# A change to a kernel

A Trainium2 kernel in raw Bass. Each change is traced through the code before it is run; then its result is given, and at the end why.

## The inputs

From the reference program:

~~~python
kernel_name = 'mk_cond_resid_d2_seqx_r4_1578d0'
~~~

The reference program's inputs, by name, type and shape:

~~~text
x: float32 [8, 256, 1024]
condB_coeff: float32 [8]
itok_B_0_23: int32 [8]
mask_Bx4096x4096_ik1: int32 [8, 1024, 1024]
L0_cond_W: float32 [1024, 1024]
L0_cond_b: float32 [1024]
L1_cond_W: float32 [1024, 1024]
L1_cond_b: float32 [1024]
L1_cond_lora_As: float32 [32, 1024, 16]
L1_cond_lora_Bs: float32 [32, 16, 1024]
~~~

## The kernel

This version passes the check below. Lines that stand in the diff are not repeated here, as marked.

~~~python
from contextlib import ExitStack
import concourse.bass as bass
from concourse import mybir
ALU = mybir.AluOpType
ACT = mybir.ActivationFunctionType
F32 = mybir.dt.float32
F32R = mybir.dt.float32r
I32 = mybir.dt.int32
P = 128
BANK = 512
RING = 4
SCALING = 2.0
def cond_residual_two_layers(nc, x, coeff, slot_ids, mask, w0, b0, w1, b1, lora_a, lora_b, out):
    NB, T, D = x.shape
    SLOTS, _, R = lora_a.shape
    KT = D // P
    ST = T // P
# ... lines 18 to 29 stand in the diff
        def sem(name):
            return ctx.enter_context(nc.semaphore(name))
        ident = sb("ident", [P, P], F32)
        coeff_all = sb("coeff_all", [P, NB], F32)
        coeff_pairs = sb("coeff_pairs", [P, NB, 2], F32)
        coeff_now = sb("coeff_now", [P, 2], F32)
        ids = sb("ids", [1, NB], I32)
        b0_rows = sb("b0_rows", [KT, P], F32)
# ... lines 38 to 45 stand in the diff
        wc_lo = sb("wc_lo", [P, RING, D], F32R)
        x_rows = sb("x_rows", [P, ST, D], F32)
        x_hi = sb("x_hi", [P, KT, T], F32R)
        x_lo = sb("x_lo", [P, KT, T], F32R)
# ... lines 50 to 63 stand in the diff
        x_part_in = [sem(f"x_part_in{g}") for g in range(XG)]
        x_in = sem("x_in")
        w0_in = [sem(f"w0_in{k}") for k in range(KT)]
# ... lines 67 to 73 stand in the diff
        b1_done = sem("b1_done")
        ones_done = sem("ones_done")
        diag_done = sem("diag_done")
        lora_hi_done = sem("lora_hi_done")
        lora_lo_done = sem("lora_lo_done")
        b0_ps = sem("b0_ps")
        b0_done = sem("b0_done")
        wt_ps = sem("wt_ps")
        w0_left = sem("w0_left")
        w0_right = sem("w0_right")
        w1_hi_done = sem("w1_hi_done")
        w1_lo_done = sem("w1_lo_done")
        xt_ps = sem("xt_ps")
        x_hi_done = sem("x_hi_done")
        x_lo_done = sem("x_lo_done")
        coeff_set = sem("coeff_set")
        signed_done = sem("signed_done")
        sum_done = sem("sum_done")
        wc_hi_done = sem("wc_hi_done")
        wc_lo_done = sem("wc_lo_done")
        block_used = sem("block_used")
        y_full = sem("y_full")
        y_hi_done = sem("y_hi_done")
        y_lo_done = sem("y_lo_done")
# ... lines 98 to 123 stand in the diff
            if isinstance(b, int) and b < 0:
                return
            if k == KT - 1:
                eng.wait_ge(y_full, XG * b + XG)
            else:
                eng.wait_ge(block_used, (KT - 1) * b + k + 1)
        block = ctx.enter_context(nc.Block())
        @block.sync
        def _(sp):
            def load_x(b):
                need(sp, xt_ps, XG * b)
                sp.dma_start(x_rows[:], x_v[bass.ds(b, 1)].rearrange("a p s d -> (a p) s d")).then_inc(x_in, 16)
            def load_mask(b, k):
                need(sp, wc_lo_done, KT * b + k - RING + 1)
                sp.dma_start(masks[:, k % RING, :],
                             mask_v[bass.ds(b, 1), k].rearrange("a p o -> (a p) o")).then_inc(mask_in[k % RING], 16)
            def load_w0(k):
                need(sp, wt_ps, 2 * (k // 2 * 2 - 4))
                sp.dma_start(w0_blocks[k], w0_v[k]).then_inc(w0_in[k], 16)
            def load_w1(c):
                sp.wait_ge(wt_ps, 4 * (c + 2))
# ... lines 145 to 153 stand in the diff
            for g in range(XG):
                sp.dma_start(x_rows[:, :, g * XC:(g + 1) * XC],
                             x_v[0][:, :, g * XC:(g + 1) * XC]).then_inc(x_part_in[g], 16)
# ... lines 157 to 167 stand in the diff
            load_w1(1)
            load_mask(1, 0)
            sp.wait_ge(ids_in, 16)
            load_lora(0)
            load_x(1)
            load_w1(2)
            load_mask(1, 1)
            load_w1(3)
            for k in range(2, KT):
                load_mask(1, k)
            with sp.Fori(1, NB - 1) as b:
                load_lora(b)
                load_x(b + 1)
                for k in range(KT):
                    load_mask(b + 1, k)
            load_lora(NB - 1)
        @block.gpsimd
        def _(pool):
            pool.memset(ident[:], 0.0).then_inc(ident_zero, 1)
            pool.wait_ge(ident_zero, 1)
            pool.affine_select(out=ident[:], in_=ident[:], compare_op=ALU.not_equal, fill=1.0, base=0,
                               pattern=[[-1, P]], channel_multiplier=1).then_inc(ident_done, 1)
            pool.wait_ge(consts_in, 32)
            pool.tensor_scalar(coeff_pairs[:, :, 0], coeff_all[:], 2.0, None, ALU.mult).then_inc(pairs_done, 1)
            pool.tensor_scalar(coeff_pairs[:, :, 1], coeff_all[:], -1.0, None, ALU.mult).then_inc(pairs_done, 1)
            pool.wait_ge(ident_done, 1)
            for k in range(KT):
                pool.wait_ge(w0_in[k], 16)
                blk = w0_blocks[k][:, k, :]
                pool.tensor_tensor(blk, blk, ident[:], ALU.add).then_inc(diag_done, 1)
            pool.wait_ge(diag_done, KT)
            pool.wait_ge(b1_in, 32)
            pool.tensor_copy(b_stack[LR:KS, :], b_raw[LR:KS, :]).then_inc(b1_done, 1)
            pool.wait_ge(b1_done, 1)
            pool.tensor_tensor(b_stack[LR:KS, :], b_raw[LR:KS, :], b_stack[LR:KS, :].bitcast(F32),
                               ALU.subtract).then_inc(b1_done, 1)
            pool.wait_ge(b1_done, 2)
            pool.tensor_copy(b_stack[LR:LR + 1, :], b_raw[LR:LR + 1, :]).then_inc(b1_done, 1)
            pool.wait_ge(b1_done, 3)
            for c in (0, 3):
                pool.wait_ge(w1_in[c], 16)
                for n in range(4):
# ... lines 210 to 222 stand in the diff
        def _(pe):
            def weight_group(j):
                if j < WG:
                    k, h = divmod(j, 2)
                    src = [w0_blocks[k][:, 4 * h + n, :] for n in range(4)]
                    if h == 0:
                        pe.wait_ge(w0_in[k], 16)
                        pe.wait_ge(diag_done, k + 1)
                else:
                    c, g = divmod(j - WG, 4)
                    src = [w1_chunks[c][:, n, g * P:(g + 1) * P] for n in range(4)]
                    if g == 0:
                        pe.wait_ge(w1_in[c], 16)
                        pe.wait_ge(diag_done, KT + (4, 4, 4, 8)[c])
                bank = weight_bank(j)
                if j < WG + 2:
                    need(pe, (w0_left, w0_right)[j % 2], j // 2)
                elif j < WG + 4:
                    pe.wait_ge(x_lo_done, XG)
                elif WG + KT <= j < WG + KT + 4:
                    pe.wait_ge(y_lo_done, PAIR * (j - WG - KT + 1))
                else:
                    pe.wait_ge(w1_lo_done, j - WG - 3)
# ... lines 246 to 272 stand in the diff
                for o in range(KT):
                    acc = y_ps[o // PAIR][:, (o % PAIR) * T:(o % PAIR + 1) * T]
                    for n, (w, xs) in enumerate(((wc_hi, x_hi), (wc_hi, x_lo), (wc_lo, x_hi))):
                        ins = pe.matmul(acc, w[:, k % RING, o * P:(o + 1) * P], xs[:, k, :],
                                        start=(k == 0 and o % PAIR == 0 and n == 0),
                                        stop=(k == KT - 1 and n == 2), skip_group_check=True)
                    if k == KT - 1 and o % PAIR == PAIR - 1:
# ... lines 280 to 355 stand in the diff
            batch(0, first=True)
            with pe.Fori(1, NB - 1) as b:
                batch(b)
            batch(NB - 1, last=True)
        @block.scalar
        def _(act):
            def set_coeff(b):
                need(act, signed_done, KT * b)
                act.activation(coeff_now[:], coeff_pairs[:, bass.ds(b, 1), :].rearrange("p a n -> p (a n)"),
                               ACT.Copy).then_inc(coeff_set, 1)
                act.wait_ge(coeff_set, b + 1)
            def signed_mask(b, k):
                act.wait_ge(mask_in[k % RING], 16 * (2 * b + k // RING + 1))
                act.activation(sums[:, k % RING, :], masks[:, k % RING, :], ACT.Identity,
                               bias=coeff_now[:, 1:2], scale=coeff_now[:, 0:1]).then_inc(signed_done, 1)
            def weights_high(b, k):
                act.wait_ge(sum_done, KT * b + k + 1)
                block_read(act, b, k - RING)
                act.activation(wc_hi[:, k % RING, :], sums[:, k % RING, :], ACT.Copy).then_inc(wc_hi_done, 1)
            def step(b, k, more=True, first=False):
                if first and k == 0:
                    weights_high(b, k)
                if k < KT - 1:
                    signed_mask(b, k + 1)
                elif more:
                    set_coeff(b + 1)
                    signed_mask(b + 1, 0)
                if not (first and k == 0):
# ... lines 384 to 390 stand in the diff
                act.activation(w0_t[:, k, 0:BANK], weight_bank(2 * k)[:], ACT.Copy).then_inc(w0_left, 1)
# ... lines 392 to 421 stand in the diff
                    step(b, k, not last and not first, first)
                    if first and k < 2:
                        x_high(0, k + 2)
                    if first and k < KT - 2:
                        w0_left_copy(k + 2)
                    if first and k >= KT - 2:
                        for j in range(4 * k - 8, 4 * k - 4):
# ... lines 429 to 469 stand in the diff
            for j in range(2):
                act.dma_start(b_raw[LR + j:LR + j + 1, :], b1.rearrange("(a n) -> a n", a=1)).then_inc(b1_in, 16)
            x_high(0, 0)
            act.wait_ge(pairs_done, 2)
            set_coeff(0)
            signed_mask(0, 0)
            w0_left_copy(0)
            x_high(0, 1)
            w0_left_copy(1)
            act.wait_ge(b0_ps, 1)
            act.activation(b0_cols[:], y_ps[0][:, 0:KT], ACT.Copy).then_inc(b0_done, 1)
            act.wait_ge(b0_done, 1)
            batch(0, first=True)
# ... lines 483 to 490 stand in the diff
                dve.wait_ge(signed_done, KT * b + k + 1)
                if isinstance(b, int) and b == 0:
                    dve.wait_ge(w0_left, k + 1)
                    dve.wait_ge(w0_right, k + 1)
                dve.tensor_tensor(sums[:, k % RING, :], sums[:, k % RING, :], w0_t[:, k, :],
                                  ALU.add).then_inc(sum_done, 1)
            def weights_low(b, k):
                dve.wait_ge(wc_hi_done, KT * b + k + 1)
                dve.wait_ge(sum_done, KT * b + k + 1)
                dve.tensor_tensor(wc_lo[:, k % RING, :], sums[:, k % RING, :],
                                  wc_hi[:, k % RING, :].bitcast(F32), ALU.subtract).then_inc(wc_lo_done, 1)
            def step(b, k, more=True, first=False):
                if first and k == 0:
                    weights_low(b, k)
                if k < KT - 1:
                    weights_sum(b, k + 1)
                elif more:
                    weights_sum(b + 1, 0)
                if not (first and k == 0):
                    weights_low(b, k)
            def w0_right_copy(k):
                dve.wait_ge(wt_ps, 2 * k + 2)
                dve.tensor_copy(w0_t[:, k, BANK:D], weight_bank(2 * k + 1)[:]).then_inc(w0_right, 1)
# ... lines 514 to 527 stand in the diff
                for o in range(PAIR * g, PAIR * (g + 1)):
# ... lines 529 to 539 stand in the diff
                    if first and k < 2:
                        x_low(0, k + 2)
                    if first and k < KT - 2:
                        w0_right_copy(k + 2)
                    if first and k >= KT - 2:
                        for j in range(4 * k - 8, 4 * k - 4):
                            w1_low(j)
                for g in range(XG):
                    y_low(b, g)
# ... lines 549 to 573 stand in the diff
            x_low(0, 1)
            w0_right_copy(1)
            dve.wait_ge(b0_done, 1)
            batch(0, first=True)
            with dve.Fori(1, NB - 1) as b:
                batch(b)
            batch(NB - 1, last=True)
def kernel(x, condB_coeff, itok_B_0_23, mask_Bx4096x4096_ik1, L0_cond_W, L0_cond_b, L1_cond_W, L1_cond_b,
           L1_cond_lora_As, L1_cond_lora_Bs):
    import numpy as np
    import concourse.bacc as bacc
    from concourse.bass_utils import run_bass_kernel_spmd
    nc = bacc.Bacc("TRN2", target_bir_lowering=False, num_devices=1, dynamic_dma_scratch_size=1024)
    given = {"x": x, "coeff": condB_coeff, "slot_ids": itok_B_0_23, "mask": mask_Bx4096x4096_ik1,
             "w0": L0_cond_W, "b0": L0_cond_b, "w1": L1_cond_W, "b1": L1_cond_b,
             "lora_a": L1_cond_lora_As, "lora_b": L1_cond_lora_Bs}
    arrays, args = {}, []
    for name, a in given.items():
        a = np.ascontiguousarray(a)
        arrays[f"in_{name}"] = a
        args.append(nc.dram_tensor(f"in_{name}", a.shape, mybir.dt.from_np(a.dtype), kind="ExternalInput").ap())
    args.append(nc.dram_tensor("out", arrays["in_x"].shape, F32, kind="ExternalOutput").ap())
    cond_residual_two_layers(nc, *args)
    result = run_bass_kernel_spmd(nc, [arrays], core_ids=[0])
    return result.results[0]["out"]
~~~

## The check

Each version is built for the chip and then run in the instruction-level simulator with its race detector on. The run must end, and the outputs must be finite and agree with the reference within bounds. A version can fail by a data race, a semaphore race, a deadlock, NaN or inf, wrong values, a read of memory that it has not written, or a refusal by the build. The simulator fills memory that was never written with NaN and refuses most reads of bytes that still belong to an earlier tile.

## Change 1, to the kernel above

~~~diff
--- before.py
+++ after.py
@@ -18,12 +18,13 @@
     NH = D // BANK
     PAIR = BANK // T
     XG = KT // PAIR
-    OG = ST * NH
+    NG = 3
+    EDGES = (0, 352, 696, R + D)
     WG = 2 * KT
     W1C = 2 * NH
-    LR = 3 * 2 * R
+    LR = 4 * R
     KS = LR + 2
-    assert PAIR == 2 and ST == 2 and NH == 2 and XG == 4 and OG == 4 and LR == 96
+    assert PAIR == 2 and ST == 2 and NH == 2 and XG == 4 and LR == 64
     with ExitStack() as ctx:
         def sb(name, shape, dt):
             return ctx.enter_context(nc.sbuf_tensor(name, shape, dt))
@@ -38,8 +39,8 @@
         b0_cols = sb("b0_cols", [P, KT], F32)
         w_stage = sb("w_stage", [P, 2, 2 * D], F32)
         w0_t = sb("w0_t", [P, KT, D], F32)
-        w1_hi = sb("w1_hi", [P, KT, D], F32R)
-        w1_lo = sb("w1_lo", [P, KT, D], F32R)
+        w1_hi = sb("w1_hi", [P, KT, R + D], F32R)
+        w1_lo = sb("w1_lo", [P, KT, R + D], F32R)
         masks = sb("masks", [P, RING, D], I32)
         sums = masks[:].bitcast(F32)
         wc_hi = sb("wc_hi", [P, RING, D], F32R)
@@ -50,14 +51,14 @@
         y_hi = sb("y_hi", [P, KT, T], F32R)
         y_lo = sb("y_lo", [P, KT, T], F32R)
         a_raw = sb("a_raw", [P, KT, R], F32)
-        a_parts = sb("a_parts", [P, KT, 3, 2 * R], F32R)
         b_raw = sb("b_raw", [P, D], F32)
         b_stack = sb("b_stack", [P, D], F32R)
-        h_stack = sb("h_stack", [P, T], F32R)
-        z_rows = sb("z_rows", [P, OG, BANK], F32)
+        h_rows = sb("h_rows", [P, ST, KS], F32R)
+        h_stack = sb("h_stack", [KS, T], F32R)
+        z_rows = sb("z_rows", [P, ST, D], F32)
         y_ps = [ctx.enter_context(nc.psum_tensor(f"y_ps{j}", [P, BANK], F32)) for j in range(XG)]
-        z_ps = [ctx.enter_context(nc.psum_tensor(f"z_ps{j}", [P, BANK], F32)) for j in range(2)]
-        t_ps = [ctx.enter_context(nc.psum_tensor(f"t_ps{j}", [P, BANK], F32)) for j in range(2)]
+        z_ps = [ctx.enter_context(nc.psum_tensor(f"z_ps{j}", [P, BANK], F32)) for j in range(NG)]
+        t_ps = ctx.enter_context(nc.psum_tensor("t_ps", [P, BANK], F32))
         consts_in = sem("consts_in")
         ids_in = sem("ids_in")
         b1_in = sem("b1_in")
@@ -67,7 +68,7 @@
         w1_in = [sem(f"w1_in{c}") for c in range(W1C)]
         mask_in = [sem(f"mask_in{j}") for j in range(RING)]
         lora_in = sem("lora_in")
-        z_out = [sem(f"z_out{g}") for g in range(OG)]
+        z_out = [sem(f"z_out{s}") for s in range(ST)]
         ident_zero = sem("ident_zero")
         ident_done = sem("ident_done")
         pairs_done = sem("pairs_done")
@@ -98,26 +99,31 @@
         h_full = sem("h_full")
         h_hi_done = sem("h_hi_done")
         h_lo_done = sem("h_lo_done")
+        ht_ps = sem("ht_ps")
+        h_stacked = sem("h_stacked")
         z_full = sem("z_full")
         z_done = sem("z_done")
         x_v = x.rearrange("b (s p) d -> b p s d", p=P)
         mask_v = mask.rearrange("b (k p) o -> b k p o", p=P)
-        out_v = out.rearrange("b (s p) (h n) -> b s h p n", p=P, n=BANK)
+        out_v = out.rearrange("b (s p) n -> b s p n", p=P)
         w0_v = w0.rearrange("(a p) (q c) -> q p a c", p=P, c=P)
         w1_v = w1.rearrange("(h a p) (q c) -> h q p a c", p=P, h=NH, c=BANK)
         la_v = lora_a.rearrange("s (k p) r -> s p k r", p=P)
-        stages = [w_stage[:, 0], w_stage[:, 1], z_rows[:].rearrange("p g n -> p (g n)")]
+        stages = [w_stage[:, 0], w_stage[:, 1], z_rows[:].rearrange("p s n -> p (s n)")]
         w0_blocks = [stages[k // 2 % 3][:, k % 2 * D:(k % 2 + 1) * D].rearrange("p (a c) -> p a c", c=P)
                      for k in range(KT)]
         w1_chunks = [stages[(c + 1) % 3].rearrange("p (a c) -> p a c", c=BANK) for c in range(W1C)]
-        t_bank = (0, 1, 1, 0)
         def need(eng, s, n):
             if not (isinstance(n, int) and n <= 0):
                 eng.wait_ge(s, n)
         def weight_bank(j):
             if j < WG:
                 return z_ps[j % 2]
-            return (z_ps + t_ps)[j % 4] if j < WG + KT else y_ps[j % 4]
+            return (z_ps + [t_ps])[j % 4] if j < WG + KT else y_ps[j % 4]
+        def x_bank(b, g):
+            if isinstance(b, int) and b == 0:
+                return (t_ps, z_ps[2])[g % 2]
+            return (t_ps, z_ps[2], t_ps, y_ps[3])[g]
         def block_read(eng, b, k):
             if k < 0:
                 b, k = b - 1, k + KT
@@ -145,9 +151,9 @@
                 sp.dma_start(w1_chunks[c], w1_v[c // 2, c % 2]).then_inc(w1_in[c], 16)
             def load_lora(b):
                 slot = sp.value_load(ids[0:1, bass.ds(b, 1)], min_val=0, max_val=SLOTS - 1)
-                need(sp, lora_lo_done, 4 * b)
+                need(sp, lora_lo_done, 2 * b)
                 sp.dma_start(a_raw[:], la_v[bass.ds(slot, 1)].rearrange("a p k r -> (a p) k r")).then_inc(lora_in, 16)
-                for j in range(6):
+                for j in range(4):
                     sp.dma_start(b_raw[j * R:(j + 1) * R, :],
                                  lora_b[bass.ds(slot, 1)].rearrange("a r o -> (a r) o")).then_inc(lora_in, 16)
             XC = D // XG
@@ -157,11 +163,11 @@
                 load_w0(g)
                 load_mask(0, g)
             load_w0(4)
+            load_mask(0, 4)
             load_w0(5)
             load_w0(6)
-            load_mask(0, 4)
+            load_mask(0, 5)
             load_w0(7)
-            load_mask(0, 5)
             load_w1(0)
             load_mask(0, 6)
             load_mask(0, 7)
@@ -210,13 +216,12 @@
                     blk = w1_chunks[c][:, n, n * P:(n + 1) * P]
                     pool.tensor_tensor(blk, blk, ident[:], ALU.add).then_inc(diag_done, 1)
             def lora_low(b):
-                pool.wait_ge(lora_hi_done, 4 * (b + 1))
-                for n in range(3):
-                    pool.tensor_tensor(a_parts[:, :, n, R:2 * R], a_raw[:],
-                                       a_parts[:, :, n, 0:R].bitcast(F32), ALU.subtract).then_inc(lora_lo_done, 1)
-                pool.wait_ge(lora_lo_done, 4 * b + 3)
-                pool.tensor_tensor(b_stack[4 * R:LR, :], b_raw[4 * R:LR, :],
-                                   b_stack[4 * R:LR, :].bitcast(F32), ALU.subtract).then_inc(lora_lo_done, 1)
+                pool.wait_ge(lora_hi_done, 2 * (b + 1))
+                pool.tensor_tensor(w1_lo[:, :, 0:R], a_raw[:], w1_hi[:, :, 0:R].bitcast(F32),
+                                   ALU.subtract).then_inc(lora_lo_done, 1)
+                pool.wait_ge(lora_lo_done, 2 * b + 1)
+                pool.tensor_tensor(b_stack[2 * R:LR, :], b_raw[2 * R:LR, :],
+                                   b_stack[2 * R:LR, :].bitcast(F32), ALU.subtract).then_inc(lora_lo_done, 1)
             with pool.Fori(0, NB) as b:
                 lora_low(b)
         @block.tensor
@@ -246,27 +251,31 @@
                 for n in range(4):
                     ins = pe.transpose(bank[:, n * P:(n + 1) * P], src[n], ident[:])
                 ins.then_inc(wt_ps, 1)
-            def x_group(b, g):
+            def x_group(b, g, first=False):
                 if isinstance(b, int) and b == 0:
                     pe.wait_ge(x_part_in[g], 16)
                 elif g == 0:
                     pe.wait_ge(x_in, 16 * b)
-                if isinstance(b, int) and b == 1 and g < 2:
-                    pe.wait_ge(w1_lo_done, 7 + g)
-                if g == 2:
-                    pe.wait_ge(x_lo_done, XG * b + 2)
-                if g == 3:
+                if first:
+                    if b == 0:
+                        need(pe, x_lo_done, g - 1)
+                    else:
+                        pe.wait_ge(w1_lo_done, (8, 7, 8, 16)[g])
+                if g == 1 and not (first and b == 0):
+                    need(pe, z_done, NG * ST * (b - 1))
+                if g == 2 and not (first and b == 0):
                     pe.wait_ge(x_lo_done, XG * b + 1)
-                    need(pe, h_lo_done, b)
-                bank = t_ps[t_bank[g]]
+                bank = x_bank(b, g)
                 for n in range(PAIR):
                     for s in range(ST):
                         ins = pe.transpose(bank[:, n * T + s * P:n * T + (s + 1) * P],
                                            x_rows[:, s, (PAIR * g + n) * P:(PAIR * g + n + 1) * P], ident[:])
                 ins.then_inc(xt_ps, 1)
             def layer0_block(b, k):
-                if k % PAIR == 0:
-                    pe.wait_ge(x_lo_done, XG * b + k // PAIR + 1)
+                if isinstance(b, int) and b == 0 and k % PAIR == 0:
+                    pe.wait_ge(x_lo_done, k // PAIR + 1)
+                elif k == 0:
+                    pe.wait_ge(x_lo_done, XG * (b + 1))
                 if k == 0:
                     need(pe, y_lo_done, KT * b)
                 pe.wait_ge(wc_lo_done, KT * b + k + 1)
@@ -280,76 +289,79 @@
                         ins.then_inc(y_full, 1)
                 if k < KT - 1:
                     ins.then_inc(block_used, 1)
-            def layer1_group(b, g, ks=range(KT), first=False):
-                s, h = g % ST, g // ST
-                if g == 0 and first:
-                    pe.wait_ge(w1_lo_done, WG // 2)
-                if g == 2 and first:
-                    pe.wait_ge(w1_lo_done, WG)
+            def layer1_group(b, s, g, ks=range(KT), first=False, last=False):
                 if ks[0] == 0:
-                    need(pe, z_done, OG * b + g - 1)
+                    need(pe, z_done, NG * (ST * b + s - 1) + g + 1)
+                    if g == 2 and s == 0 and not last:
+                        pe.wait_ge(x_lo_done, XG * (b + 1) + 2)
+                    if s == 0 and g == 0:
+                        pe.wait_ge(lora_lo_done, 2 * (b + 1))
+                    if first and s == 0:
+                        pe.wait_ge(w1_lo_done, (KT, 2 * KT, 2 * KT)[g])
                 for k in ks:
-                    if g == 0:
+                    if s == 0 and g == 0:
                         pe.wait_ge(y_lo_done, KT * b + k + 1)
                     for n, (ys, w) in enumerate(((y_hi, w1_hi), (y_hi, w1_lo), (y_lo, w1_hi))):
-                        pe.matmul(z_ps[g % 2][:], ys[:, k, s * P:(s + 1) * P], w[:, k, h * BANK:(h + 1) * BANK],
-                                  start=(k == 0 and n == 0), stop=False)
-            def lora_hidden(b, first, last):
-                if first:
+                        ins = pe.matmul(z_ps[g][:, 0:EDGES[g + 1] - EDGES[g]], ys[:, k, s * P:(s + 1) * P],
+                                        w[:, k, EDGES[g]:EDGES[g + 1]],
+                                        start=(k == 0 and n == 0), stop=(g == 0 and k == KT - 1 and n == 2),
+                                        skip_group_check=True)
+                if g == 0 and ks[-1] == KT - 1:
+                    ins.then_inc(h_full, 1)
+            def turn_h(b, s):
+                if isinstance(b, int) and b == 0 and s == 0:
                     pe.wait_ge(ones_done, 1)
+                pe.wait_ge(h_hi_done, 2 * (ST * b + s + 1))
+                pe.wait_ge(h_lo_done, 2 * (ST * b + s + 1))
+                pe.transpose(y_ps[s][0:KS, 0:P], h_rows[:, s, :].bitcast(F32), ident[:]).then_inc(ht_ps, 1)
+            def close_group(b, s, g):
+                lo = R if g == 0 else 0
+                if isinstance(b, int) and b == 0 and s == 0 and g == 0:
                     pe.wait_ge(b1_done, 3)
-                pe.wait_ge(lora_lo_done, 4 * (b + 1))
-                if not last:
-                    pe.wait_ge(x_lo_done, XG * (b + 1) + 1)
-                for k in range(KT):
-                    for n, ys in enumerate((y_hi, y_lo)):
-                        ins = pe.matmul(t_ps[0][0:LR, 0:T], a_parts[:, k].rearrange("p n r -> p (n r)"), ys[:, k, :],
-                                        start=(k == 0 and n == 0), stop=(k == KT - 1 and n == 1))
-                ins.then_inc(h_full, 1)
-            def close_group(b, g):
-                s, h = g % ST, g // ST
                 if g == 0:
-                    pe.wait_ge(h_lo_done, b + 1)
-                    pe.wait_ge(h_hi_done, b + 1)
-                pe.matmul(z_ps[g % 2][:], h_stack[0:KS, s * P:(s + 1) * P], b_stack[0:KS, h * BANK:(h + 1) * BANK],
-                          start=False, stop=True).then_inc(z_full, 1)
+                    pe.wait_ge(h_stacked, ST * b + s + 1)
+                pe.matmul(z_ps[g][:, lo:EDGES[g + 1] - EDGES[g]], h_stack[0:KS, s * P:(s + 1) * P],
+                          b_stack[0:KS, EDGES[g] + lo - R:EDGES[g + 1] - R],
+                          start=False, stop=True, skip_group_check=True).then_inc(z_full, 1)
             def batch(b, first=False, last=False):
                 for k in range(KT):
                     layer0_block(b, k)
                     if first:
                         if k == 0:
-                            x_group(0, 3)
+                            x_group(0, 3, True)
                         for j in (range(2 * k + 6, 2 * k + 8) if k < 5 else range(4 * k - 4, 4 * k) if k < 7 else ()):
                             weight_group(j)
                 if not last:
-                    x_group(b + 1, 0)
-                    x_group(b + 1, 1)
-                layer1_group(b, 0, first=first)
+                    x_group(b + 1, 0, first)
+                    x_group(b + 1, 1, first)
+                layer1_group(b, 0, 0, range(KT // 2), first, last)
                 if first:
                     for j in range(24, 28):
                         weight_group(j)
-                lora_hidden(b, first, last)
-                layer1_group(b, 1, range(KT // 2))
-                close_group(b, 0)
+                layer1_group(b, 0, 0, range(KT // 2, KT), first, last)
                 if first:
                     for j in range(28, 32):
                         weight_group(j)
-                layer1_group(b, 1, range(KT // 2, KT))
-                close_group(b, 1)
-                if not last:
-                    x_group(b + 1, 2)
-                    x_group(b + 1, 3)
-                for g in (2, 3):
-                    layer1_group(b, g, first=first)
-                    close_group(b, g)
+                for s in range(ST):
+                    if s > 0:
+                        layer1_group(b, s, 0, last=last)
+                    layer1_group(b, s, 1, range(KT // 2), first, last)
+                    turn_h(b, s)
+                    layer1_group(b, s, 1, range(KT // 2, KT), first, last)
+                    if not last:
+                        x_group(b + 1, 2 + s, first)
+                    close_group(b, s, 0)
+                    close_group(b, s, 1)
+                    layer1_group(b, s, 2, range(KT), first, last)
+                    close_group(b, s, 2)
             pe.wait_ge(ident_done, 1)
             for g in range(2):
-                x_group(0, g)
+                x_group(0, g, True)
                 weight_group(2 * g)
                 weight_group(2 * g + 1)
             pe.wait_ge(consts_in, 32)
             pe.transpose(y_ps[0][:, 0:KT], b0_rows[:], ident[0:KT, 0:KT]).then_inc(b0_ps, 1)
-            x_group(0, 2)
+            x_group(0, 2, True)
             weight_group(4)
             weight_group(5)
             pe.wait_ge(b0_done, 1)
@@ -384,7 +396,7 @@
                     weights_high(b, k)
             def x_high(b, g):
                 act.wait_ge(xt_ps, XG * b + g + 1)
-                act.activation(x_hi[:, PAIR * g:PAIR * (g + 1), :], t_ps[t_bank[g]][:].rearrange(
+                act.activation(x_hi[:, PAIR * g:PAIR * (g + 1), :], x_bank(b, g)[:].rearrange(
                     "p (n t) -> p n t", n=PAIR), ACT.Copy).then_inc(x_hi_done, 1)
             def w0_left_copy(k):
                 act.wait_ge(wt_ps, 2 * k + 1)
@@ -392,30 +404,36 @@
             def w1_high(j):
                 act.wait_ge(wt_ps, j + 1)
                 h, k = divmod(j - WG, KT)
-                act.activation(w1_hi[:, k, h * BANK:(h + 1) * BANK], weight_bank(j)[:],
+                act.activation(w1_hi[:, k, R + h * BANK:R + (h + 1) * BANK], weight_bank(j)[:],
                                ACT.Copy).then_inc(w1_hi_done, 1)
             def y_high(b, g):
                 act.wait_ge(y_full, XG * b + g + 1)
                 for o in range(PAIR * g, PAIR * (g + 1)):
                     act.activation(y_hi[:, o, :], y_ps[g][:, (o % PAIR) * T:(o % PAIR + 1) * T], ACT.Identity,
                                    bias=b0_cols[:, o:o + 1]).then_inc(y_hi_done, 1)
-            def h_high(b):
-                act.wait_ge(h_full, b + 1)
-                act.activation(h_stack[0:LR, :], t_ps[0][0:LR, 0:T], ACT.Copy, scale=SCALING).then_inc(h_hi_done, 1)
-            def z_copy(b, g):
-                act.wait_ge(z_full, OG * b + g + 1)
-                need(act, z_out[g], 16 * b)
-                act.activation(z_rows[:, g, :], z_ps[g % 2][:], ACT.Copy).then_inc(z_done, 1)
-            def store(b, g):
-                s, h = g % ST, g // ST
-                act.wait_ge(z_done, OG * b + g + 1)
-                act.dma_start(out_v[bass.ds(b, 1), s, h].rearrange("a p n -> (a p) n"),
-                              z_rows[:, g, :]).then_inc(z_out[g], 16)
+            def h_high(b, s):
+                act.wait_ge(h_full, ST * b + s + 1)
+                for n in (0, 2):
+                    act.activation(h_rows[:, s, n * R:(n + 1) * R], z_ps[0][:, 0:R], ACT.Copy,
+                                   scale=SCALING).then_inc(h_hi_done, 1)
+            def h_copy(b, s):
+                act.wait_ge(ht_ps, ST * b + s + 1)
+                act.activation(h_stack[:, s * P:(s + 1) * P], y_ps[s][0:KS, 0:P], ACT.Copy).then_inc(h_stacked, 1)
+            def z_copy(b, s, g):
+                act.wait_ge(z_full, NG * (ST * b + s) + g + 1)
+                if g == 0:
+                    need(act, z_out[s], 16 * b)
+                lo = R if g == 0 else 0
+                act.activation(z_rows[:, s, EDGES[g] + lo - R:EDGES[g + 1] - R],
+                               z_ps[g][:, lo:EDGES[g + 1] - EDGES[g]], ACT.Copy).then_inc(z_done, 1)
+            def store(b, s):
+                act.wait_ge(z_done, NG * (ST * b + s + 1))
+                act.dma_start(out_v[bass.ds(b, 1), s].rearrange("a p n -> (a p) n"),
+                              z_rows[:, s, :]).then_inc(z_out[s], 16)
             def lora_high(b):
-                act.wait_ge(lora_in, 16 * 7 * (b + 1))
-                need(act, z_full, OG * b)
-                for n in range(3):
-                    act.activation(a_parts[:, :, n, 0:R], a_raw[:], ACT.Copy).then_inc(lora_hi_done, 1)
+                act.wait_ge(lora_in, 16 * 5 * (b + 1))
+                need(act, z_full, NG * ST * b)
+                act.activation(w1_hi[:, :, 0:R], a_raw[:], ACT.Copy).then_inc(lora_hi_done, 1)
                 act.activation(b_stack[0:LR, :], b_raw[0:LR, :], ACT.Copy).then_inc(lora_hi_done, 1)
             def batch(b, first=False, last=False):
                 for k in range(0 if first else RING, KT):
@@ -429,41 +447,46 @@
                             w1_high(j)
                     if k == RING + 1 and not first:
                         lora_high(b)
+                if first:
+                    lora_high(b)
                 for g in range(XG):
                     y_high(b, g)
                 if not last:
                     x_high(b + 1, 0)
                     x_high(b + 1, 1)
                 if first:
-                    lora_high(b)
+                    for j in range(24, 28):
+                        w1_high(j)
                     set_coeff(b + 1)
                     signed_mask(b + 1, 0)
-                if not last:
-                    step(b + 1, 0)
-                if not last and not first:
-                    step(b + 1, 1)
-                if first:
-                    for j in range(24, 28):
-                        w1_high(j)
-                h_high(b)
+                else:
+                    if not last:
+                        step(b + 1, 0)
+                h_high(b, 0)
                 if first:
                     for j in range(28, 32):
                         w1_high(j)
+                    step(b + 1, 0)
+                h_copy(b, 0)
+                if not last:
+                    x_high(b + 1, 2)
                     step(b + 1, 1)
+                z_copy(b, 0, 0)
+                z_copy(b, 0, 1)
                 if not last:
                     step(b + 1, 2)
-                z_copy(b, 0)
+                z_copy(b, 0, 2)
                 store(b, 0)
-                z_copy(b, 1)
-                if not last:
-                    x_high(b + 1, 2)
+                h_high(b, 1)
+                h_copy(b, 1)
+                if not last:
                     x_high(b + 1, 3)
+                z_copy(b, 1, 0)
+                z_copy(b, 1, 1)
+                if not last:
+                    step(b + 1, 3)
+                z_copy(b, 1, 2)
                 store(b, 1)
-                if not last:
-                    step(b + 1, 3)
-                for g in (2, 3):
-                    z_copy(b, g)
-                    store(b, g)
             act.dma_start(coeff_all[:], coeff.rearrange("(a n) -> a n", a=1).to_broadcast([P, NB])).then_inc(consts_in, 16)
             act.dma_start(b0_rows[:], b0.rearrange("(k p) -> k p", p=P)).then_inc(consts_in, 16)
             act.dma_start(ids[:], slot_ids.rearrange("(a n) -> a n", a=1)).then_inc(ids_in, 16)
@@ -483,8 +506,8 @@
             with act.Fori(1, NB - 1) as b:
                 batch(b)
             batch(NB - 1, last=True)
-            for g in range(OG):
-                act.wait_ge(z_out[g], 16 * NB)
+            for s in range(ST):
+                act.wait_ge(z_out[s], 16 * NB)
         @block.vector
         def _(dve):
             def weights_sum(b, k):
@@ -514,14 +537,14 @@
             def x_low(b, g):
                 dve.wait_ge(x_hi_done, XG * b + g + 1)
                 dve.tensor_tensor(x_lo[:, PAIR * g:PAIR * (g + 1), :],
-                                  t_ps[t_bank[g]][:].rearrange("p (n t) -> p n t", n=PAIR),
+                                  x_bank(b, g)[:].rearrange("p (n t) -> p n t", n=PAIR),
                                   x_hi[:, PAIR * g:PAIR * (g + 1), :].bitcast(F32),
                                   ALU.subtract).then_inc(x_lo_done, 1)
             def w1_low(j):
                 dve.wait_ge(w1_hi_done, j - WG + 1)
                 h, k = divmod(j - WG, KT)
-                dve.tensor_tensor(w1_lo[:, k, h * BANK:(h + 1) * BANK], weight_bank(j)[:],
-                                  w1_hi[:, k, h * BANK:(h + 1) * BANK].bitcast(F32),
+                dve.tensor_tensor(w1_lo[:, k, R + h * BANK:R + (h + 1) * BANK], weight_bank(j)[:],
+                                  w1_hi[:, k, R + h * BANK:R + (h + 1) * BANK].bitcast(F32),
                                   ALU.subtract).then_inc(w1_lo_done, 1)
             def y_low(b, g):
                 dve.wait_ge(y_hi_done, KT * b + PAIR * (g + 1))
@@ -529,11 +552,12 @@
                     dve.scalar_tensor_tensor(out=y_lo[:, o, :], in0=y_ps[g][:, (o % PAIR) * T:(o % PAIR + 1) * T],
                                              scalar=b0_cols[:, o:o + 1], in1=y_hi[:, o, :].bitcast(F32),
                                              op0=ALU.add, op1=ALU.subtract).then_inc(y_lo_done, 1)
-            def h_low(b):
-                dve.wait_ge(h_hi_done, b + 1)
-                dve.scalar_tensor_tensor(out=h_stack[2 * R:4 * R, :], in0=t_ps[0][2 * R:4 * R, 0:T], scalar=SCALING,
-                                         in1=h_stack[2 * R:4 * R, :].bitcast(F32),
-                                         op0=ALU.mult, op1=ALU.subtract).then_inc(h_lo_done, 1)
+            def h_low(b, s):
+                dve.wait_ge(h_hi_done, 2 * (ST * b + s + 1))
+                for n in (1, 3):
+                    dve.scalar_tensor_tensor(out=h_rows[:, s, n * R:(n + 1) * R], in0=z_ps[0][:, 0:R], scalar=SCALING,
+                                             in1=h_rows[:, s, 0:R].bitcast(F32),
+                                             op0=ALU.mult, op1=ALU.subtract).then_inc(h_lo_done, 1)
             def batch(b, first=False, last=False):
                 for k in range(0 if first else RING, KT):
                     step(b, k, not last and not first, first)
@@ -549,25 +573,26 @@
                 if not last:
                     x_low(b + 1, 0)
                     x_low(b + 1, 1)
-                    if first:
-                        weights_sum(b + 1, 0)
-                    step(b + 1, 0)
-                if not last and not first:
-                    step(b + 1, 1)
                 if first:
                     for j in range(24, 28):
                         w1_low(j)
-                h_low(b)
+                    weights_sum(b + 1, 0)
+                elif not last:
+                    step(b + 1, 0)
+                h_low(b, 0)
                 if first:
                     for j in range(28, 32):
                         w1_low(j)
+                    step(b + 1, 0)
+                if not last:
+                    x_low(b + 1, 2)
                     step(b + 1, 1)
-                if not last:
                     step(b + 1, 2)
-                    x_low(b + 1, 2)
+                h_low(b, 1)
+                if not last:
                     x_low(b + 1, 3)
                     step(b + 1, 3)
-            dve.memset(h_stack[LR:P, :].bitcast(F32), 1.0).then_inc(ones_done, 1)
+            dve.memset(h_rows[:, :, LR:KS].bitcast(F32), 1.0).then_inc(ones_done, 1)
             x_low(0, 0)
             w0_right_copy(0)
             weights_sum(0, 0)
~~~

### Trace

1. Hunks in order.
   - Constants: NG=3, EDGES, LR=64, KS=66. `LR == 64` gives R=16, and D=1024, T=256, KT=8.
   - `w1_hi`/`w1_lo` widen to 1040 columns.
   - `a_parts` goes, `h_rows` comes, `h_stack` and `z_rows` are reshaped. PSUM becomes y_ps×4, z_ps×3, t_ps×1.
   - `z_out` is per s. New `ht_ps`, `h_stacked`. `x_bank` replaces `t_bank`.
   - SP: five LoRA DMAs per batch, mask loads 4 and 5 earlier.
   - Pool: two `lora_lo_done` per batch.
   - PE: new waits in `x_group`, `layer0_block`, `layer1_group`; `turn_h`; new order in `batch`.
   - ACT and DVE: new `h_*`, `z_copy`, `store`, order.

2. Space. PSUM is 4+3+1 = 8 banks, exactly all. SBUF loses 8·3·32·4 = 3072 bytes of `a_parts`, gains 1024 for the w1 pair and 528 for `h_rows`. It shrinks.

3. Columns. Group widths are 352, 344, 344, each inside one 512-column bank. Group 0 columns 0..15 hold y·A and 16..351 hold outputs 0..335; `close_group` and `z_copy` both use `EDGES[g] + lo - R`. w1 half h sits at 16+512h. Group 0 ends at output 336 and waits `w1_lo_done` 8; group 1 reaches 680 and waits 16. Consistent.

4. Are weight banks reused too early in the first batch? Groups 16..23 rotate z0, z1, z2, t. Groups 18 and 19 wait `x_lo_done` 4, after which both x banks have been read. Group 20 waits `w1_lo_done` 1 for group 16. Groups 24..27 use y_ps after `y_lo_done` 2, 4, 6, 8; group 28 waits `w1_lo_done` 9. All covered.

5. x banks, b=0. Groups 0..3 use t, z2, t, z2. `need(pe, x_lo_done, g - 1)` makes group 2 wait 1 and group 3 wait 2. Correct.
   b=1: `(8, 7, 8, 16)[g]`. Group 0 in t_ps follows weight 23 (8th), group 1 in z_ps[2] follows weight 22 (7th), group 3 in y_ps[3] follows weight 31 (16th). Group 2 also waits `x_lo_done` 5, the reader of group 0.
   Middle batch: group 0 of b+1 overwrites t_ps, last holding group 2 of b; `layer0_block` at k=0 waited `XG * (b + 1)`, all four groups. Group 1 in z_ps[2] waits `z_done` 6b, every copy of batch b−1. Group 3 in y_ps[3] follows the `y_lo_done` 8(b+1) wait of layer 1 on the same queue.

6. Does layer 1 overwrite x group 1 in z_ps[2]? `if g == 2 and s == 0 and not last` waits `x_lo_done` 4(b+1)+2, which closes it. The last batch has no such group. Does layer 0 of b+1 overwrite group 3 in y_ps[3]? The 4(b+2) wait at its k=0 precedes any y write.

7. z banks. `NG * (ST * b + s - 1) + g + 1` for b=0, s=0 is −2, −1, 0 and is skipped; for s=1 it is 1, 2, 3; for b=1, s=0 it is 4, 5, 6. `z_copy` increments in exactly that order.

8. Hidden path. `h_full` rises on the last group-0 matmul. ACT reads z_ps[0] twice, and DVE waits `h_hi_done` 2(2b+s+1), so those reads of one bank do not overlap. `turn_h` waits both counts, hence `close_group` cannot write z_ps[0] under a reader. Could has_written bits of z_ps[0] be cleared between? Intervening writes go to z_ps[1], y_ps, t_ps. The Trainium skill's PSUM page says `first_mm` clears only its own bank, so columns 16..351 accumulate. Columns 0..15 are not read after.

9. `turn_h` writes y_ps[s], last read by `y_low`, and in the first batch by `w1_low`. Group 1 already waited `w1_lo_done` 16 there. `h_copy` must finish before the next layer 0 writes y_ps[s]; `close_group` waits `h_stacked` 2b+s+1 earlier on PE. Overwriting `h_rows[:, s]` or `h_stack` in the next batch follows `h_full` or `ht_ps` from PE instructions issued after the old readers; the skill's TensorE page says matmuls complete in program order.

10. Stack contents. `h_rows` is hi, lo, hi, lo, 1, 1; `b_stack` rows are hi, hi, lo, lo of B, then b1 high at 64 and low at 65. The products match. Ones are written by `dve.memset(h_rows[:, :, LR:KS]...)` and `turn_h` waits `ones_done`; `b1_done` 3 is awaited before the first close. So every transposed byte has a writer. Start partitions 0, 32 and 64 are quadrant starts; `scalar_tensor_tensor` has one PSUM tensor.

11. LoRA reuse. `lora_high` waits `lora_in` 80(b+1) = five DMAs and `z_full` 6b, so old A columns and `b_stack` are finished. `lora_low` follows `lora_hi_done` 2(b+1); PE waits `lora_lo_done` 2(b+1). Reload waits 2b, after both users of `a_raw` and `b_raw`.

12. Can SP now stall? `load_mask(0, 4)` waits `wc_lo_done` 1, which of the w0 blocks needs only 0 and 1, transposed in the preamble. `load_mask(0, 5)` waits 2: `weights_sum(0, 2)` precedes `weights_low(0, 1)`, needing block 2. Block 7 comes later and nothing before needs it. Next, `load_w1(0)` needs `wt_ps` 8 and mask (0,7) needs `wc_lo_done` 4, hence block 4, already loaded.

13. First-batch tail. `lora_high(0)` before `y_high` needs SP past `load_mask(1, 0)` (`wc_lo_done` 5): available. Pool reaches `lora_low(0)` after `w1_in[3]`, which needs `wt_ps` 20; 24 groups are issued before layer 1. ACT `h_high(0,0)` needs `h_full` 1, PE's second half; then weights 28..31 on PE, ACT and DVE; then group 1. ACT `step(1,0)` needs `sum_done` 9, from DVE `weights_sum(1,0)` before `h_low(0,0)`. `h_copy(0,0)` then `x_high(1,2)`: PE issues x group 2 without needing `h_stacked`. DVE `step(1,2)` waits for ACT `step(1,2)`, behind z copies 0 and 1, whose closes wait only for `b1_done` 3 and `h_stacked` 1. `h_low(0,1)` follows `h_high(0,1)`, and PE s=1 needs `z_done` 1 and 2. No cycle.

14. Middle tail. DVE `step(b+1,0)` pairs with ACT's; `x_high(b+1,3)` needs PE after `turn_h(b,1)`, which needs `h_low(b,1)`, issued before `x_low(b+1,3)`. Steps 0..3 all run, and the next batch starts at RING=4. The last batch skips them.

15. Stores. `z_copy` waits `z_out[s]` 16b at g=0, before later pieces of that row on the same queue; `store` waits all three copies; the end waits 16·NB. First writes to `z_rows`, also staging for w1 chunk 1, follow transposes 20..23 on PE.

16. Weighing. No fault is found on the printed lines. Riskiest is x group 1 sharing z_ps[2] with layer-1 group 2, closed by `pe.wait_ge(x_lo_done, XG * (b + 1) + 2)` one way and `need(pe, z_done, NG * ST * (b - 1))` the other. The hidden lines could still name a removed buffer, but none is shown to. The forecast is a pass.

Verdict before the run: it passes the check (chance of passing: 85 in 100).

### Result

The version passed the check.

## Why change 1 passed

A near version failed with a data race:

~~~text
PsumBankConflict: PSUM bank conflict (core 0): PE WRITE(y_ps3) and the earlier Activation READ(y_ps3) both use PSUM bank 3, partitions 0-31, and nothing orders them: the earlier instruction is Activation instruction #83 and engine PE is only synchronized with Activation instructions through #82.
Prior Instruction I-1942 : ACT Activation wait:S[xt_ps]>=8 out=[dt.float32r@x_hi_set+1536:[[2048, 128], [1, 512]]] in=[dt.float32@y_ps3_set:[[512, 128], [1, 512]], 0, 1, 0] func=ActivationFunctionType.Copy  update:S[x_hi_done]++1
[cut]
~~~

From that version to this one:

~~~diff
--- before.py
+++ after.py
@@ -273,6 +273,8 @@
                 ins.then_inc(xt_ps, 1)
             def layer0_block(b, k):
-                if k % PAIR == 0:
-                    pe.wait_ge(x_lo_done, XG * b + k // PAIR + 1)
+                if isinstance(b, int) and b == 0 and k % PAIR == 0:
+                    pe.wait_ge(x_lo_done, k // PAIR + 1)
+                elif k == 0:
+                    pe.wait_ge(x_lo_done, XG * (b + 1))
                 if k == 0:
                     need(pe, y_lo_done, KT * b)
~~~

The tightest place is `y_ps[3]`, which `x_bank` returns for x group 3 of every batch except 0. `layer0_block(b, 0)` runs `for o in range(KT)`, so its first block already writes all four y banks. For b=1, `elif k == 0: pe.wait_ge(x_lo_done, XG * (b + 1))` waits for 8. `x_low(1, 3)` is the eighth increment and itself waits for `x_hi_done` 8, so both readers of the bank have finished.

The near version waited `XG * b + k // PAIR + 1`: 5 at k=0, reaching 8 only at k=6. That orders each x block before its use as an operand, but not the bank before its reuse as an output. The message fits: Activation I-1942 waits `xt_ps` >= 8, which is `x_high(1, 3)`, while PE is synchronized only through Activation #82 and the read is #83. The PE instruction is cut off; likely it is the o=6 matmul of `layer0_block(1, 0)`.

The rule is in the message and in the Trainium skill's PSUM page: a TensorE write and a ScalarE read of one bank and quadrant must be ordered. Batch 0 is safe with the stepwise wait because its x groups use only `t_ps` and `z_ps[2]`.

The trace in hindsight. The forecast was right. Step 6 decided it: it asked whether layer 0 of b+1 overwrites group 3 in `y_ps[3]` and closed that with the 4(b+2) wait at k=0, the line the near version lacked. Recounted: groups of 352, 344 and 344 columns; `w1_lo_done` values (8, 7, 8, 16); `z_done` thresholds 4, 5, 6 for b=1, s=0; `lora_in` 80 per batch; `wt_ps` 20 for chunk 3. Step 16 called `z_ps[2]` the riskiest access; the near failure was in `y_ps[3]`, already closed in step 6. The pass settles the simulator's view of the step 12 to 14 ordering, and nothing about the chip.

To carry over. When a change parks an input in a PSUM bank that a later matmul loop uses as output, check that the wait before the loop's first write covers every reader of that bank, not only the operand block needed at that step.
